# A change to a kernel

A Trainium2 kernel in Tile. Each change is traced through the code before it is run; then its result is given, and at the end why.

## The inputs

From the reference program:

~~~python
kernel_name = 'mk_adj_preln_d2_adj_512_3d8471'
def setup_inputs(seed: int = 0):
    np.random.seed(seed)
    _w = jnp.asarray
    def _rec_inputs():
        import jax
        import jax.numpy as jnp
        _gk = jax.random.key(seed)
        x = -0.0003929 + 0.9999 * jax.random.normal(jax.random.fold_in(_gk, 1), (64, 256, 512), jnp.float32)
        _a = jax.random.bernoulli(jax.random.fold_in(_gk, 2), 0.0625, (256, 256))
        _a = jnp.logical_or(_a, jnp.swapaxes(_a, -1, -2))
        _a = jnp.logical_or(_a, jnp.eye(256, dtype=bool))
        _af = _a.astype(jnp.float32)
        _af = _af * jax.random.uniform(jax.random.fold_in(_gk, 3), (256, 256), jnp.float32, 0.05, 1)
        adj = _af
        return x, adj
    x, adj = _rec_inputs()
    def _L0_gnn_setup():
        import jax, jax.numpy as jnp
        import numpy as np
        B, N, D, O = (8, 4096, 512, 512)
        key = jax.random.key(seed)
        k1, k2, k3, k4 = jax.random.split(key, 4)
        x = jax.random.normal(k1, (B, N, D), dtype=jnp.float32)
        adj = jax.random.uniform(k2, (N, N), dtype=jnp.float32)
        weight = jax.random.normal(k3, (D, O), dtype=jnp.float32) * 0.02
        bias = jax.random.normal(k4, (O,), dtype=jnp.float32) * 0.02
        return {'x': x, 'adj': adj, 'weight': weight, 'bias': bias}
    _L0_gnn_all = _L0_gnn_setup()
    _L0_gnn_in = {k: v for k, v in _L0_gnn_all.items() if k in ('weight', 'bias', )}
    del _L0_gnn_all
    def _L1_gnn_setup():
        import jax, jax.numpy as jnp
        import numpy as np
        B, N, D, H = (4, 2048, 512, 8)
        HD = D // H
        key = jax.random.key(seed)
        ks = jax.random.split(key, 10)
        x = jax.random.normal(ks[0], (B, N, D), dtype=jnp.float32)
        adj = (jax.random.uniform(ks[1], (N, N)) < 0.1).astype(jnp.float32)
        s = 1.0 / np.sqrt(D)
        Wq = jax.random.normal(ks[2], (D, D), dtype=jnp.float32) * s
        Wk = jax.random.normal(ks[3], (D, D), dtype=jnp.float32) * s
        Wv = jax.random.normal(ks[4], (D, D), dtype=jnp.float32) * s
        Wo = jax.random.normal(ks[5], (D, D), dtype=jnp.float32) * s
        bq = jnp.zeros((D,), jnp.float32)
        bk = jnp.zeros((D,), jnp.float32)
        bv = jnp.zeros((D,), jnp.float32)
        bo = jnp.zeros((D,), jnp.float32)
        return {'x': x, 'adj': adj, 'Wq': Wq, 'bq': bq, 'Wk': Wk, 'bk': bk, 'Wv': Wv, 'bv': bv, 'Wo': Wo, 'bo': bo}
    _L1_gnn_all = _L1_gnn_setup()
    _L1_gnn_in = {k: v for k, v in _L1_gnn_all.items() if k in ('Wq', 'bq', 'Wk', 'bk', 'Wv', 'bv', 'Wo', 'bo', )}
    del _L1_gnn_all
    return {
        "x": x,
        "adj": adj,
        "L0_gnn_weight": _L0_gnn_in["weight"],
        "L0_gnn_bias": _L0_gnn_in["bias"],
        "L1_gnn_Wq": _L1_gnn_in["Wq"],
        "L1_gnn_bq": _L1_gnn_in["bq"],
        "L1_gnn_Wk": _L1_gnn_in["Wk"],
        "L1_gnn_bk": _L1_gnn_in["bk"],
        "L1_gnn_Wv": _L1_gnn_in["Wv"],
        "L1_gnn_bv": _L1_gnn_in["bv"],
        "L1_gnn_Wo": _L1_gnn_in["Wo"],
        "L1_gnn_bo": _L1_gnn_in["bo"],
    }
~~~

## The kernel

This version passes the check below. Parts that the changes do not touch are left out, as marked.

~~~python
from contextlib import ExitStack
import concourse.bass as bass
import concourse.tile as tile
from concourse import mybir
from concourse.masks import make_identity
from concourse._compat import with_exitstack
F32 = mybir.dt.float32
I32 = mybir.dt.int32
AF = mybir.ActivationFunctionType
ALU = mybir.AluOpType
AX = mybir.AxisListType
P = 128
# ... lines 13 to 41 left out
def general_path(tc, x, adj, w0, b0, wq, bq, wk, bk, wv, bv, wo, bo, out):
    nc = tc.nc
    B, N, D = x.shape
    H, HD = 8, D // 8
    DC, NT, HP = D // P, N // P, H // 2
    with ExitStack() as ctx:
# ... lines 48 to 50 left out
        small = ctx.enter_context(tc.tile_pool(name="g_small", bufs=2))
        psum = ctx.enter_context(tc.tile_pool(name="g_psum", bufs=1, space=bass.MemoryType.PSUM))
# ... lines 53 to 69 left out
        pa = psum.tile([P, NT, N], F32, tag="mm", name="g_pa", bufs=2)
# ... lines 71 to 78 left out
        def body(i):
            xt = act.tile([P, NT, D], F32, name="g_xt")
# ... lines 81 to 86 left out
            for t in range(NT):
                nc.scalar.activation(h[:, t, :], xt[:, t, :], AF.Relu, bias=nb[:, t:t + 1], scale=rs[:, t:t + 1])
            nc.gpsimd.tensor_tensor(xt, xt, b0_r[:, None, :].to_broadcast([P, NT, D]), op=ALU.add)
            yT = act.tile([P, DC, N], F32, name="g_yT")
            for d in range(DC):
                ps = psum.tile([P, N], F32, tag="mm", name=f"g_py{d}", bufs=2)
# ... lines 93 to 95 left out
                nc.scalar.copy(yT[:, d, :], ps)
            x1 = act.tile([P, NT, D], F32, name="g_x1")
            mv = small.tile([P, NT, 2], F32, name="g_mv1")
            for t in range(NT):
                ps = psum.tile([P, D], F32, tag="mm", name=f"g_pw{t}", bufs=2)
                for d in range(DC):
                    nc.tensor.matmul(ps, yT[:, d, t * P:(t + 1) * P], w0_sb[:, d, :],
                                     start=(d == 0), stop=(d == DC - 1))
                nc.vector.tensor_tensor(x1[:, t, :], ps, xt[:, t, :], op=ALU.add)
                moments(nc, small, mv, t, x1[:, t, :], "g1")
            rs, nb = norm_scales(nc, small, mhalf, mv, "g1")
            h1T = act.tile([P, DC, N], F32, name="g_h1T")
            for t in range(NT):
                h1 = act.tile([P, D], F32, name="g_h1")
                nc.scalar.activation(h1, x1[:, t, :], AF.Relu, bias=nb[:, t:t + 1], scale=rs[:, t:t + 1])
                ps = psum.tile([P, DC, P], F32, tag="mm", name=f"g_ph{t}", bufs=2)
                for d in range(DC):
                    nc.tensor.transpose(ps[:, d, :], h1[:, d * P:(d + 1) * P], ident)
                nc.vector.tensor_copy(h1T[:, :, t * P:(t + 1) * P], ps)
            nc.gpsimd.tensor_tensor(x1, x1, bo_r[:, None, :].to_broadcast([P, NT, D]), op=ALU.add)
            qk = []
            for w, bias, n in ((wq_sb, bq_c, "q"), (wk_sb, bk_c, "k")):
                o = act.tile([P, HP, N], F32, name=f"g_{n}T")
                for m in range(HP):
                    ps = psum.tile([P, N], F32, tag="mm", name=f"g_p{n}{m}", bufs=2)
                    for d in range(DC):
                        nc.tensor.matmul(ps, w[:, d, m * P:(m + 1) * P], h1T[:, d, :],
                                         start=(d == 0), stop=(d == DC - 1))
                    nc.scalar.activation(o[:, m, :], ps, AF.Identity, bias=bias[:, m:m + 1])
                qk.append(o)
            v = act.tile([P, NT, D], F32, name="g_v")
            for t in range(NT):
                ps = psum.tile([P, D], F32, tag="mm", name=f"g_pv{t}", bufs=2)
                for d in range(DC):
                    nc.tensor.matmul(ps, h1T[:, d, t * P:(t + 1) * P], wv_sb[:, d, :],
                                     start=(d == 0), stop=(d == DC - 1))
                nc.vector.tensor_tensor(v[:, t, :], ps, bv_r, op=ALU.add)
            oT = act.tile([P, HP, N], F32, name="g_oT")
            for hp in range(HP):
# ... lines 135 to 141 left out
                nc.vector.scalar_tensor_tensor(a.rearrange("p (j t) m -> p j (t m)", j=2), ps, SCALE, mask_b,
                                               op0=ALU.mult, op1=ALU.add)
                nmax = small.tile([P, 2 * NT], F32, name="g_nmax")
                nc.vector.tensor_reduce(nmax, a, AX.X, ALU.max, negate=True)
                den = small.tile([P, 2 * NT], F32, name="g_den")
                for i4 in range(2 * NT):
                    nc.scalar.activation(a[:, i4, :], a[:, i4, :], AF.Exp, bias=nmax[:, i4:i4 + 1],
                                         accum_out=den[:, i4:i4 + 1])
                rden = small.tile([P, 2 * NT], F32, name="g_rden")
                nc.vector.reciprocal(rden, den)
                for i4 in range(2 * NT):
                    nc.gpsimd.tensor_scalar(a[:, i4, :], a[:, i4, :], rden[:, i4:i4 + 1], None, op0=ALU.mult)
                po = psum.tile([P, N], F32, tag="po", name=f"g_po{hp}")
                aT = att.tile([P, 2, NT, N], F32, tag="aT", name=f"g_aT{hp}")
                for j in range(2):
                    ps = psum.tile([P, NT, N], F32, tag="mm", name=f"g_tr{hp}{j}", bufs=2)
# ... lines 158 to 161 left out
                    nc.scalar.copy(aT[:, j], ps)
# ... lines 163 to 166 left out
            for t in range(NT):
                ps = psum.tile([P, D], F32, tag="mm", name=f"g_pp{t}", bufs=2)
# ... lines 169 to 171 left out
                nc.vector.tensor_tensor(x1[:, t, :], ps, x1[:, t, :], op=ALU.add)
# ... lines 173 to 192 left out
):
    nc = tc.nc
    B, N, D = x.shape
    H, HD = 8, D // 8
    DC = D // P
    NT = N // P
    GB = 2
    T = GB * NT
    GN = GB * N
    NG = B // GB
    HQ = 2
    HF = D // 2
    assert (N, D, HD, GN) == (256, 512, 64, 512)
    keep = ctx.enter_context(tc.tile_pool(name="keep", bufs=1))
    stats = keep.tile([P, 2, NG * HQ], F32, name="stats")
# ... lines 208 to 211 left out
    xpool = main.enter_context(tc.tile_pool(name="x", bufs=4))
    act = main.enter_context(tc.tile_pool(name="act", bufs=1))
    tmp = main.enter_context(tc.tile_pool(name="tmp", bufs=3))
    small = main.enter_context(tc.tile_pool(name="small", bufs=4))
    psum = main.enter_context(tc.tile_pool(name="psum", bufs=1, space=bass.MemoryType.PSUM))
    main.enter_context(tc.manual_schedule())
    free_banks, bank_of = list(range(8)), {}
    def bank(shape, name):
        i = free_banks.pop(0)
        t = psum.tile(shape, F32, tag=f"bank{i}", name=name)
        bank_of[id(t)] = (i, t)
        return t
    def give(t):
        free_banks.append(bank_of.pop(id(t))[0])
    clock, later, entered = [0], [], [0]
    def after(delay, fn, *args):
        entered[0] += 1
        later.append((clock[0] + delay, entered[0], fn, args))
    def tick():
# ... lines 231 to 233 left out
        for _, _, fn, args in due:
            fn(*args)
    X, H0, Q, K, V, OT = {}, {}, {}, {}, {}, {}
# ... lines 237 to 239 left out
    def blocks_of(xt, i, k):
        return xt[32 * i:32 * i + 32, k * NT:(k + 1) * NT, :]
    def load(g):
        X[g] = xpool.tile([P, T, D], F32, tag="x", name=f"x_{g}")
        for k in range(GB):
            for i in range(NI):
                nc.sync.dma_start(blocks_of(X[g], i, k), by_block(x[g * GB + k], i))
    def quarter(xt, i, k):
        return xt[:, k * NT:(k + 1) * NT, i * HF:(i + 1) * HF]
    X1 = [dram.tile([GB, N, D], F32, name=f"residual_{g}") for g in range(NG)]
    HT = [dram.tile([P, DC, NI, GB, N // NI], F32, name=f"hidden_{g}") for g in range(NG)]
    load(0)
    adj_r = tmp.tile([P, NT, N], F32, tag="u", name="adj_r")
# ... lines 253 to 263 left out
    def turn_adjacency():
        adj_p = tmp.tile([P, NT, N], F32, tag="u", name="adj_p")
# ... lines 266 to 268 left out
        pa = bank([P, NT, N], "pa")
        for t in range(NT):
            for u in range(NT):
                nc.tensor.transpose(pa[:, t, u * P:(u + 1) * P],
                                    adj_p[:, u, t * P:(t + 1) * P], ident)
        nc.vector.tensor_copy(adjT, pa)
        give(pa)
# ... lines 276 to 278 left out
    top_b = top[:, None, :].to_broadcast([P, 2 * NT, N])
    def masks():
        adj_sb = tmp.tile([P, NT, N], F32, tag="u", name="adj_sb")
        nc.sync.dma_start(adj_sb, adj.rearrange("(t p) m -> p t m", p=P))
        yield
        pm = bank([P, NT, N], "pm")
# ... lines 285 to 287 left out
        nc.vector.tensor_scalar(maskT, pm, -1.0, 1.0, op0=ALU.mult, op1=ALU.add)
        give(pm)
        yield
        nc.vector.tensor_scalar(maskT, maskT, MASKED, None, op0=ALU.mult)
        yield
        nc.vector.tensor_scalar(adj_sb, adj_sb, -1.0, 1.0, op0=ALU.mult, op1=ALU.add)
        yield
        nc.vector.tensor_scalar(adj_sb, adj_sb, MASKED, None, op0=ALU.mult)
        yield
        rowmax = small.tile([P, NT], F32, tag="rowmax", name="rowmax", bufs=1)
        nc.vector.tensor_reduce(rowmax, adj_sb, AX.X, ALU.max)
        spread = tmp.tile([P, NT, P], F32, tag="u", name="spread")
        nc.vector.tensor_copy(spread, rowmax[:, :, None].to_broadcast([P, NT, P]))
        yield
        pt = bank([P, N], "pt")
        for t in range(NT):
            nc.tensor.transpose(pt[:, t * P:(t + 1) * P], spread[:, t, :], ident)
        nc.vector.tensor_copy(top, pt)
        give(pt)
    L1 = {}
    def load_layer1(n):
        w, bias = {"q": (wq, bq), "k": (wk, bk), "v": (wv, bv), "o": (wo, bo)}[n]
        if n in "qk":
            L1[n] = load_weight(nc, const, w, f"w{n}_sb"), load_column(nc, const, bias, f"b{n}_c")
        elif n == "v":
            L1[n] = load_weight(nc, const, w, "wv_sb"), None
        else:
            bv_c = const.tile([P, DC], F32, name="bv_c")
            wo_sb = const.tile([P, DC, D], F32, name="wo_sb")
# ... lines 317 to 322 left out
            L1[n] = wo_sb, load_row(nc.sync, const, bias, "bo_r"), bv_c
    def out_bias():
        wo_sb, bo_r, bv_c = L1["o"]
        bvb = tmp.tile([P, DC, P], F32, tag="u", name="bvb")
        nc.vector.tensor_copy(bvb, bv_c[:, :, None].to_broadcast([P, DC, P]))
        yield
        ps = bank([P, D], "pbo")
        for d in range(DC):
            nc.tensor.matmul(ps, bvb[:, d, :], wo_sb[:, d, :], start=(d == 0), stop=(d == DC - 1))
        nc.vector.tensor_tensor(bo_r, ps, bo_r, op=ALU.add)
        give(ps)
    W = {}
    def weight_sums(eng, w, n, spread=None):
        def part(i, j):
            return w[:, 2 * j:2 * j + 2, i * HF:(i + 1) * HF]
        s = {m: const.tile([P, 2, HF], F32, name=f"w{n}_{m}") for m in ("s1", "s2", "s4")}
        ops = ((s["s1"], part(1, 0), part(1, 1), ALU.add), (s["s2"], s["s1"], part(0, 0), ALU.subtract),
               (part(1, 0), part(0, 0), part(1, 0), ALU.subtract), (s["s4"], part(0, 1), s["s2"], ALU.subtract))
        for i, (o, p, q, op) in enumerate(ops):
            todo = lambda o=o, p=p, q=q, op=op: eng.tensor_tensor(o, p, q, op=op)
            if spread is None:
                todo()
            else:
                after(spread[i], todo)
        W[n] = dict(s, a11=part(0, 0), a12=part(0, 1), a22=part(1, 1), s3=part(1, 0))
    class Halves:
        def __init__(self, name, tokens, which):
            self.tokens = tokens
            self.t = {n: act.tile([P, 2, N], F32, tag=f"{n}{which}", name=f"{n}_{name}")
                      for n in ("t1", "t2", "t3", "t4")}
        def operand(self, n, c=slice(0, 2)):
            if n[0] == "t":
                return self.t[n][:, c, :]
            j, k = int(n[1]) - 1, int(n[2]) - 1
            return self.tokens[k][:, 2 * j:2 * j + 2, :][:, c, :]
        def sums(self, eng, which=("t1", "t2", "t3", "t4"), c=slice(0, 2)):
            args = {"t1": ("b12", "b11"), "t2": ("b22", "t1"), "t3": ("b22", "b12"), "t4": ("b21", "t2")}
            for n in which:
                p, q = args[n]
                eng.tensor_tensor(self.t[n][:, c, :], self.operand(p, c), self.operand(q, c), op=ALU.subtract)
    def product(ps, s, a, halves, b, by_token, start=True, stop=True):
        for m in range(2):
            for c in range(2):
                w, y = s[a][:, c, :], halves.operand(b, c)
# ... lines 367 to 413 stand in the diff
        for a in ONCE:
# ... lines 415 to 424 stand in the diff
        def __init__(self, x, t):
            self.x, self.t = x, t
        def operand(self, n):
            if n[0] == "t":
                return self.t[..., {"t1": 0, "t3": 1, "t2": 2, "t4": 3}[n], :]
            return self.x[..., int(n[1]) - 1, int(n[2]) - 1, :]
        def sums(self, eng):
            t, op = self.t, ALU.subtract
# ... lines 433 to 503 stand in the diff
        n = T // batches
        h = []
        def scales(i):
            h.append(norm_scales(nc, small, mhalf, mv[:, i * n:(i + 1) * n, :], f"0_{g}_{i}"))
            if i == 0:
                H0[g] = act.tile([P, T, D], F32, tag="h", name=f"h_{g}", bufs=2)
        def relu(t):
            rs, nb = h[t // n]
            nc.scalar.activation(H0[g][:, t, :], xt[:, t, :], AF.Relu,
                                 bias=nb[:, t % n:t % n + 1], scale=rs[:, t % n:t % n + 1])
        def bias(t):
            nc.gpsimd.tensor_tensor(xt[:, t, :], xt[:, t, :], b0_r, op=ALU.add)
        for t in range(T):
            after(moments_at[t], moments, nc, small, mv, t, xt[:, t, :], f"0_{g}")
            if (t + 1) % n == 0:
                after(scales_at[t // n], scales, t // n)
            after(relus_at[t], relu, t)
            after(biases_at[t], bias, t)
    def layer0(g):
        xt, h = X.pop(g), H0.pop(g)
        yT = act.tile([P, DC, GN], F32, tag=f"yT{g % 2}", name=f"yT_{g}")
        halves = Halves(f"y_{g}", [yT[:, :, k * N:(k + 1) * N] for k in range(GB)], g % 2 if g < NG - 1 else 0)
        pss = {}
        def adjacency(d, b):
            if d not in pss:
                pss[d] = bank([P, GN], f"py_{g}_{d}")
            for k in range(NT):
                nc.tensor.matmul(pss[d][:, b * N:(b + 1) * N], h[:, b * NT + k, d * P:(d + 1) * P],
                                 adjT[:, k, :], start=(k == 0), stop=(k == NT - 1))
        if g == 0:
            for d in range(DC):
                adjacency(d, 0)
        for d in range(DC):
            for b in range(1 if g == 0 else 0, GB):
                adjacency(d, b)
# ... lines 539 to 557 stand in the diff
                                     bias=nb[:, t:t + 1], scale=rs[:, t:t + 1])
        def turn(k):
            for t in range(NT):
                nc.vector.transpose(r[:, :, k, t, :], h1[:, k * NT + t, :].rearrange("p (j b) -> p j b", b=32))
        def leave_residual(k):
            for i in range(NI):
                nc.sync.dma_start(by_block(X1[g][k], i), blocks_of(xt, i, k))
        def leave_hidden():
# ... lines 566 to 574 stand in the diff
            if done.count(k) == 2:
                s = slice(k * NT, (k + 1) * NT)
                for t in range(k * NT, (k + 1) * NT):
                    nc.vector.bn_aggr(mv[:, t, :], st[t])
                rs, nb = norm_scales(nc, small, mhalf, mv[:, s, :], f"1_{g}_{k}")
                wait = 2 if g < NG - 1 else 3
                after(wait, relu, k, rs, nb)
                after(1 if len(done) < 4 else 2, leave_residual, k)
# ... lines 583 to 589 stand in the diff
        for k in range(GB):
            nc.sync.dma_start(H1T[g][:, k].rearrange("p d n -> p (d n)").rearrange("p (i n) -> p i n", n=N // NI),
                              HT[g][:, :, :, k, :].rearrange("p d i n -> p (d i) n"))
    def load_residual(g):
        X[g] = xpool.tile([P, T, D], F32, tag="x", name=f"x1_{g}")
# ... lines 595 to 663 stand in the diff
        for c in range(2):
            for b in range(GB):
                ps = [bank([P, NT * N], f"sc_{g}_{qd}_{c}{b}_{j}") for j in range(2)]
                q, k = Q[g][qd, b], K[g][qd, b]
                for kt in range(NT):
                    for j in range(2):
                        nc.tensor.matmul(ps[j][:, kt * N:(kt + 1) * N],
                                         k[j * HD:(j + 1) * HD, c, kt * P:(kt + 1) * P],
                                         q[j * HD:(j + 1) * HD, c, :], start=True, stop=True)
                a = A[c, b] = pair[c][:, b]
                for j in range(2):
# ... lines 675 to 685 stand in the diff
    def key_sum(g, qd, c, b):
        if c + b == 0:
            AS["all"] = act.tile([P, 2, GB, 2, N], F32, tag="h1", name=f"as_{g}_{qd}")
        AS[c, b] = AS["all"][:, c, b]
        a4 = A[c, b].rearrange("p (j k) n -> p j k n", j=2)
        nc.gpsimd.tensor_tensor(AS[c, b], a4[:, :, 0, :], a4[:, :, 1, :], op=ALU.add)
    def attend(g, qd):
        pd = bank([P, GN], f"pden_{g}_{qd}")
        po = [bank([P, GN], f"pav_{g}_{qd}_{f}") for f in range(2)]
        for b in range(GB):
            for h in range(4):
                nc.tensor.matmul(pd[h * 32:(h + 1) * 32, b * N:(b + 1) * N], ones[:, 0:32], AS[h // 2, b][:, h % 2, :],
                                 start=True, stop=True, tile_position=(0, h * 32))
        for b in range(GB):
            v = V[g][qd, b]
            for k in range(NT):
                for f in range(2):
                    for h in range(4):
                        nc.tensor.matmul(po[f][h * 32:(h + 1) * 32, b * N:(b + 1) * N],
                                         v[:, k, h * HD + f * 32:h * HD + f * 32 + 32],
# ... lines 706 to 713 stand in the diff
            nc.vector.reciprocal(rden[:, c * P:(c + 1) * P], den[:, c * P:(c + 1) * P])
        early = 2 if g >= FIRST2 and (g, qd) != (NG - 1, 1) else 4
# ... lines 716 to 738 stand in the diff
    side = [[] for _ in range(NG)]
    mask_steps, bias_steps = masks(), out_bias()
    STEPS = 11
    for i, n in enumerate("qkvo"):
        side[2 + 2 * i].append((load_layer1, n))
        side[4 + 4 * i].append((lambda n: weight_sums(nc.gpsimd, L1[n][0], n, [2 + STEPS * j for j in range(4)]), n))
    for i in range(2):
        side[13 + i].append((lambda: next(bias_steps, None),))
    for i in range(7):
        side[20 + i].append((lambda: next(mask_steps, None),))
# ... lines 749 to 757 left out
    for g in range(NG):
# ... lines 759 to 763 left out
        elif g + 2 < NG:
            ready(g + 2, (1, 4, 7, 8), (9,), (16, 17, 18, 19), (17, 17, 18, 19))
        if g == NG - 2:
            hidden_sums(0, 1, 2, 16, 16)
        steps = layer0(g)
        run(steps, 4)
        if g + 3 < NG:
            load(g + 3)
        if g == NG - 3:
            load_hidden(0)
        if g == NG - 1:
            load_hidden(1)
            break
        run(steps)
    run(queries_keys(0))
# ... lines 779 to 806 stand in the diff
            tick()
            run(values(g + 1))
            if g + 2 < NG:
                hidden_sums(g + 2, 2, 3, 4, 5)
                if g + 2 >= FIRST2:
# ... lines 812 to 817 stand in the diff
    worst = small.tile([P, 1], F32, tag="worst", name="worst", bufs=1)
    nc.vector.tensor_scalar(bad, stats.rearrange("p s i -> p (s i)"), BOUND, None, op0=ALU.is_gt)
    nc.vector.tensor_reduce(worst, bad, AX.X, ALU.max)
    pf = bank([1, 1], "pf")
    nc.tensor.matmul(pf, worst, ones[:, 0:1], start=True, stop=True)
    nc.vector.tensor_copy(flag, pf)
    give(pf)
    run(last)
# ... lines 826 to 832 left out
def kernel(**inputs):
# ... lines 834 to 836 left out
    from concourse import mybir as _mybir
    from concourse.bass_utils import run_bass_kernel_spmd as _run
    nc = _bacc.Bacc("TRN2", target_bir_lowering=False, num_devices=1)
    arrays, args = {}, []
    for name in _INS:
        a = _np.ascontiguousarray(inputs[name])
        arrays[f"in_{name}_dram"] = a
        args.append(nc.dram_tensor(f"in_{name}_dram", a.shape, _mybir.dt.from_np(a.dtype), kind="ExternalInput").ap())
    for i, (shape, dtype) in enumerate(_OUTS):
        dt = _mybir.dt.from_np(_np.dtype(dtype))
        args.append(nc.dram_tensor(f"out_{i}_dram", shape, dt, kind="ExternalOutput").ap())
# ... lines 848 to 852 left out
~~~

## The check

Each version is built for the chip and then run in the instruction-level simulator with its race detector on. The run must end, and the outputs must be finite and agree with the reference within bounds. A version can fail by a data race, a semaphore race, a deadlock, NaN or inf, wrong values, a read of memory that it has not written, or a refusal by the build. The simulator fills memory that was never written with NaN and refuses most reads of bytes that still belong to an earlier tile. Tile gives a tile its slot at its first write; tiles of one tag take their slots in the order in which the code first writes them, while other ready work may be reordered; a deadlock over slots is found when the kernel is built.

## Change 1, to the kernel above

~~~diff
--- before.py
+++ after.py
@@ -367,47 +367,48 @@
                 lhs, rhs = (y[:, m * P:(m + 1) * P], w) if by_token else (w[:, m * P:(m + 1) * P], y)
                 nc.tensor.matmul(ps[:, m, :], lhs, rhs, start=(start and m + c == 0), stop=(c == 1),
                                  skip_group_check=True)
-    def project(s, halves, by_token, name, read, finish, first_half_first=False):
-        def new(n):
-            return bank([P, 2, N], f"{name}{n}")
-        pa = new("a")
+    def project(s, halves, by_token, name, place, first, done=None):
+        def put(ps, i, k):
+            first(place(i, k), ps, i)
+        def more(ps, i, k):
+            o = place(i, k)
+            add(o, ps, o)
+        def complete(i, k):
+            if done:
+                done(i, k)
+        pa = bank([P, 2, N], f"{name}a")
         product(pa, s, "a11", halves, "b11", by_token, stop=False)
-        u1 = read(pa, 1)
-        yield
-        if first_half_first:
-            pc = new("c")
-            product(pc, s, "s1", halves, "t1", by_token, stop=False)
-            c22 = read(pc, 0)
-            yield
-        pb = new("b")
+        put(pa, 0, 0)
+        yield
+        pc = bank([P, 2, N], f"{name}c")
+        product(pc, s, "s3", halves, "t3", by_token, stop=False)
+        put(pc, 1, 1)
+        yield
+        product(pa, s, "s2", halves, "t2", by_token, start=False, stop=False)
+        put(pa, 1, 0)
+        yield
+        pb = bank([P, 2, N], f"{name}b")
         product(pb, s, "a12", halves, "b21", by_token)
-        finish(pb, u1, 0, 0)
+        more(pb, 0, 0)
         give(pb)
-        yield
-        product(pa, s, "s2", halves, "t2", by_token, start=False, stop=False)
-        u2 = read(pa, 2)
-        yield
-        if not first_half_first:
-            pc = new("c")
-            product(pc, s, "s1", halves, "t1", by_token, stop=False)
-            c22 = read(pc, 0)
-            yield
-        product(pa, s, "s3", halves, "t3", by_token, start=False)
-        u3 = read(pa, 3)
-        finish(pa, c22, 1, 1)
+        complete(0, 0)
+        yield
+        product(pa, s, "s1", halves, "t1", by_token, start=False, stop=False)
+        more(pa, 1, 1)
+        complete(1, 1)
+        yield
+        product(pc, s, "a22", halves, "t4", by_token, start=False)
+        more(pc, 1, 0)
+        give(pc)
+        complete(1, 0)
+        yield
+        product(pa, s, "s4", halves, "b22", by_token, start=False)
+        put(pa, 0, 1)
         give(pa)
-        yield
-        pd = new("d")
-        product(pd, s, "a22", halves, "t4", by_token)
-        finish(pd, u3, 1, 0)
-        give(pd)
-        yield
-        product(pc, s, "s4", halves, "b22", by_token, start=False)
-        finish(pc, u2, 0, 1)
-        give(pc)
+        complete(0, 1)
         yield
     ONCE = {"a12": "b21", "a22": "t4", "s4": "b22"}
-    FIRST2 = 4
+    FIRST2 = 2
     W2, spare = {}, []
     def block_sums(n):
         todo = []
@@ -415,10 +416,10 @@
             w = W[n][a]
             def part(i, j):
                 return w[:, j, i * P:(i + 1) * P]
-            s1, s2, s3, s4 = (spare.pop(0) for _ in range(4))
-            W2[n, a] = dict(a11=part(0, 0), a12=part(0, 1), a22=part(1, 1), s1=s1, s2=s2, s3=s3, s4=s4)
+            s1, s2, s4 = (spare.pop(0) for _ in range(3))
+            W2[n, a] = dict(a11=part(0, 0), a12=part(0, 1), a22=part(1, 1), s1=s1, s2=s2, s3=part(1, 0), s4=s4)
             for o, p, q, op in ((s1, part(1, 0), part(1, 1), ALU.add), (s2, s1, part(0, 0), ALU.subtract),
-                                (s3, part(0, 0), part(1, 0), ALU.subtract), (s4, part(0, 1), s2, ALU.subtract)):
+                                (part(1, 0), part(0, 0), part(1, 0), ALU.subtract), (s4, part(0, 1), s2, ALU.subtract)):
                 todo.append((nc.gpsimd.tensor_tensor, o, p, q, op))
         return todo
     class Blocks:
@@ -433,71 +434,126 @@
             eng.tensor_tensor(t[..., 0:2, :], self.x[..., :, 1, :], self.x[..., 0, :, :], op=op)
             eng.tensor_tensor(t[..., 2, :], self.operand("b22"), t[..., 0, :], op=op)
             eng.tensor_tensor(t[..., 3, :], self.operand("b21"), t[..., 2, :], op=op)
-    def product2(own, shared, s, x, by_token, fresh):
-        q = own.rearrange("p m (n k) -> p (m n) k", k=P)
-        c11, c12, c21, c22 = (q[:, i, :] for i in ((0, 2, 1, 3) if by_token else (0, 1, 2, 3)))
-        for o, a, b, start in ((shared[:, 0, :], "a11", "b11", True), (shared[:, 1, :], "s2", "t2", False),
-                               (shared[:, 2, :], "s3", "t3", False),
-                               (c22 if fresh else shared[:, 3, :], "s1", "t1", fresh),
-                               (c11, "a12", "b21", False), (c12, "s4", "b22", False), (c21, "a22", "t4", False)):
-            lhs, rhs = s[a], x.operand(b)
-            if by_token:
-                lhs, rhs = rhs, lhs
-            nc.tensor.matmul(o, lhs, rhs, start=start, stop=True, skip_group_check=True)
-    def finish2(o, own, shared, u, by_token, fresh):
-        def quarters(t):
-            return t.rearrange("p m (n k) -> p (m n) k", k=P)
-        def spread(i, n):
-            return shared[:, i:i + 1, :].to_broadcast([P, n, P])
-        q = quarters(o)
-        lower = q[:, 1::2, :] if by_token else q[:, 2:4, :]
-        right = q[:, 2:4, :] if by_token else q[:, 1::2, :]
-        return [(o, own, u), (q, spread(0, 4), q), (q[:, 1:4, :], spread(1, 3), q[:, 1:4, :]),
-                (lower, spread(2, 2), lower),
-                (right[:, 0, :], quarters(own)[:, 3, :], right[:, 0, :]) if fresh else (right, spread(3, 2), right)]
-    def project2(n, halves, blocks, by_token, name, read, target):
+    def project2(n, halves, blocks, by_token, name, place, first, done=None, add_up=False):
         s = W[n]
-        def new(i):
-            return bank([P, 2, N], f"{name}{i}")
-        def once(own, a, i, k, u, fresh):
-            shared = bank([P, 4, P], f"{name}r")
-            product2(own, shared, W2[n, a], blocks[ONCE[a]], by_token, fresh)
-            return own, shared, finish2(target(i, k), own, shared, u, by_token, fresh)
-        def finish_all(*products):
-            for ops in zip(*(ops for _, _, ops in products)):
-                for op in ops:
-                    add(*op)
-            for own, shared, _ in products:
-                give(own)
-                give(shared)
-        pa = new("a")
+        def part(t, i, k):
+            m, h = (k, i) if by_token else (i, k)
+            t = t if m is None else t[:, m:m + 1, :]
+            return t.rearrange("p m (h j) -> p (m h) j", j=P) if h is None else t[:, :, h * P:(h + 1) * P]
+        class Inner:
+            def __init__(self, a, i, k, own, shared, fresh):
+                self.w, self.x, self.own = W2[n, a], blocks[ONCE[a]], own
+                self.sum, self.r, self.fresh = shared[:, 0:1, :], shared[:, 1:2, :], fresh
+                self.o = place(i, k)
+            def mm(self, o, a, b, start=False):
+                lhs, rhs = self.w[a], self.x.operand(b)
+                if by_token:
+                    lhs, rhs = rhs, lhs
+                nc.tensor.matmul(o[:, 0, :], lhs, rhs, start=start, stop=True, skip_group_check=True)
+            def add(self, src, i, k):
+                o = part(self.o, i, k)
+                add(o, src.to_broadcast([P, o.shape[1], P]), o)
+            def u1(self, start):
+                self.mm(self.sum, "a11", "b11", start)
+            def only(self, i, k):
+                self.mm(part(self.own, i, k), *{(0, 0): ("a12", "b21"), (0, 1): ("s4", "b22"), (1, 0): ("a22", "t4")}[i, k],
+                        start=self.fresh)
+                self.fresh = False
+            def u2(self):
+                self.mm(self.sum, "s2", "t2")
+            def s3t3(self, start=False):
+                self.mm(self.r, "s3", "t3", start)
+            def u3(self):
+                self.mm(self.sum, "s1", "t1")
+        def put(ps, i, k):
+            first(place(i, k), ps, i)
+        def more(ps, i, k):
+            o = place(i, k)
+            add(o, ps, o)
+        def complete(i, k):
+            if done:
+                done(i, k)
+        pa = bank([P, 2, N], f"{name}a")
         product(pa, s, "a11", halves, "b11", by_token, stop=False)
-        u1 = read(pa, 1)
-        yield
-        pc = new("c")
-        product(pc, s, "s1", halves, "t1", by_token, stop=False)
-        c22 = read(pc, 0)
+        put(pa, 0, 0)
+        yield
+        pc = bank([P, 2, N], f"{name}c")
+        product(pc, s, "s3", halves, "t3", by_token, stop=False)
+        put(pc, 1, 1)
         yield
         product(pa, s, "s2", halves, "t2", by_token, start=False, stop=False)
-        u2 = read(pa, 2)
-        yield
-        c12 = once(pc, "s4", 0, 1, u2, False)
-        yield
-        c11 = once(new("b"), "a12", 0, 0, u1, True)
-        finish_all(c12, c11)
-        yield
-        product(pa, s, "s3", halves, "t3", by_token, start=False)
-        u3 = read(pa, 3)
-        add(target(1, 1), pa, c22)
+        put(pa, 1, 0)
+        yield
+        pb, px = bank([P, 2, N], f"{name}b"), bank([P, 4, P], f"{name}x")
+        p2 = Inner("a12", 0, 0, pb, px[:, 0:2, :], True)
+        p4 = Inner("a22", 1, 0, pc, px[:, 2:4, :], False)
+        p2.u1(True)
+        p2.add(p2.sum, 0, 0)
+        for i, k in ((0, 0), (0, 1), (1, 0)):
+            p2.only(i, k)
+        p4.u1(False)
+        p4.add(p4.sum, 0, 0)
+        p4.only(0, 0)
+        yield
+        product(pa, s, "s1", halves, "t1", by_token, start=False, stop=False)
+        more(pa, 1, 1)
+        complete(1, 1)
+        yield
+        py = bank([P, 2, P], f"{name}y")
+        p3 = Inner("s4", 0, 1, pa, py, False)
+        def begin(src, i, k):
+            o = part(p3.o, i, k)
+            first(o, src, 0, None if by_token else i)
+        p3.u1(True)
+        if add_up:
+            p3.add(p3.sum, 0, 0)
+        else:
+            begin(p3.sum, 0, 0)
+            begin(part(pa, 1, 1), 1, 1)
+        p4.only(0, 1)
+        p4.only(1, 0)
+        for p in (p2, p4):
+            p.u2()
+            p.add(p.sum, 1, 0)
+            p.s3t3()
+            p.add(p.r, 1, None)
+        yield
+        p3.only(1, 0)
+        p3.only(0, 0)
+        p3.only(0, 1)
+        if not add_up:
+            begin(part(pa, 1, 0), 1, 0)
+            begin(part(pa, 0, 1), 0, 1)
+        p3.u2()
+        p3.add(p3.sum, 1, 0)
+        if add_up:
+            more(pa, 0, 1)
+        else:
+            p3.add(part(pa, 0, 0), 0, 0)
         give(pa)
-        yield
-        finish_all(once(new("d"), "a22", 1, 0, u3, True))
-        yield
-    def partial(name, n):
-        return tmp.tile([P, 2, N], F32, tag="u", name=f"u{n}_{name}")
+        for m, n in ((0, N), (1, P)) if add_up else ((slice(0, 3), P),):
+            o, u = (t if add_up else t.rearrange("p m (h j) -> p (m h) j", j=P) for t in (place(0, 0), pb))
+            add(o[:, m, 0:n], u[:, m, 0:n], o[:, m, 0:n])
+        give(pb)
+        more(pc, 1, 0)
+        give(pc)
+        for p in (p2, p4):
+            p.u3()
+            p.add(p.sum, None, 1)
+        give(px)
+        complete(0, 0)
+        complete(1, 0)
+        p3.s3t3()
+        p3.add(p3.r, 1, None)
+        p3.u3()
+        p3.add(p3.sum, None, 1)
+        give(py)
+        complete(0, 1)
+        yield
     def add(o, ps, u):
         nc.vector.tensor_tensor(o, ps, u, op=ALU.add)
-    RESIDUAL = {0: (1, 1), 1: (0, 0), 2: (0, 1), 3: (1, 0)}
+    def add_to(o, ps, i):
+        add(o, ps, o)
     def ready(g, moments_at, scales_at, relus_at, biases_at, batches=1):
         xt = X[g]
         mv = small.tile([P, T, 2], F32, tag="mv", name=f"mv0_{g}")
@@ -539,19 +595,15 @@
             ps = pss.pop(d)
             nc.scalar.copy(yT[:, d, :], ps)
             give(ps)
-            if d >= 2:
-                halves.sums(nc.gpsimd, ("t1", "t2"), d - 2)
+            halves.sums(nc.gpsimd, ("t1",) if d < 2 else ("t3", "t2"), d % 2)
             if d == 3:
-                halves.sums(nc.gpsimd, ("t3", "t4"))
+                halves.sums(nc.gpsimd, ("t4",))
             yield
         mv = small.tile([P, T, 2], F32, tag="mv", name=f"mv1_{g}")
         st = [small.tile([P, 2, nc.vector.BN_STATS_DIM], F32, tag="st1", name=f"st1_{g}_{t}", bufs=8) for t in range(T)]
         h1 = act.tile([P, T, D], F32, tag="h1", name=f"h1_{g}")
         r = act.tile([P, DC * NI, GB, NT, 32], F32, tag="r", name=f"r_{g}")
         done = []
-        def read(ps, n):
-            o = quarter(xt, *RESIDUAL[n])
-            add(o, ps, o)
         def relu(k, rs, nb):
             for t in range(NT):
                 nc.scalar.activation(h1[:, k * NT + t, :], xt[:, k * NT + t, :], AF.Relu,
@@ -566,9 +618,8 @@
             dst = HT[g].rearrange("(j f) d i k n -> i f d j (k n)", f=32)
             for i in range(NI):
                 nc.sync.dma_start(dst[i], r[32 * i:32 * i + 32].rearrange("p (d j) k t b -> p d j (k t b)", j=NI))
-        def finish(ps, u, i, k):
+        def finished(i, k):
             o = quarter(xt, i, k)
-            add(o, ps, o)
             for t in range(NT):
                 nc.vector.bn_stats(st[k * NT + t][:, i, :], o[:, t, :])
             done.append(k)
@@ -583,7 +634,7 @@
                 after(wait + 1, turn, k)
                 if len(done) == 4:
                     after(wait + 2, leave_hidden)
-        yield from project(W["0"], halves, True, f"w_{g}", read, finish)
+        yield from project(W["0"], halves, True, f"w_{g}", lambda i, k: quarter(xt, i, k), add_to, finished)
     H1T, HH, HO = {}, {}, {}
     def load_hidden(g):
         H1T[g] = xpool.tile([P, GB, DC, N], F32, tag="x", name=f"h1T_{g}")
@@ -595,69 +646,74 @@
         nc.sync.dma_start(X[g], X1[g].rearrange("k (t p) d -> p (k t) d", p=P))
     def hidden_sums(g, *steps):
         HH[g] = Halves(f"h_{g}", [H1T[g][:, k] for k in range(GB)], 0 if g else 1)
-        for step, n in zip(steps, ("t1", "t2", "t3", "t4")):
+        for step, n in zip(steps, ("t3", "t1", "t2", "t4")):
             after(step, HH[g].sums, nc.gpsimd, (n,))
-    H2 = {}
+    H2, O2 = {}, {}
     def block_hidden(g, step):
         t = act.tile([P, GB, 4, P], F32, tag="t2", name=f"t2_{g}")
         t4 = act.tile([P, 4, P], F32, tag="t24", name=f"t24_{g}")
         x = H1T[g][:, :, 2:4, :].rearrange("p k c (n j) -> p k c n j", j=P)
+        H2[g] = block_sums_of(x, t, HH[g], t4, nc.gpsimd, step)
+    def block_outputs(g, eng, step):
+        x = OT[g][:, 2:4, :].rearrange("p c (k n j) -> p k c n j", k=GB, j=P)
+        if g < NG - 1:
+            t4 = act.tile([P, 4, P], F32, tag="t24o", name=f"t24o_{g}")
+            t = AS["rest"][:, 2:4, :].rearrange("p k (q j) -> p k q j", j=P)
+        else:
+            t4 = act.tile([P, 4, P], F32, tag="t24", name=f"t24o_{g}")
+            t = act.tile([P, GB, 4, P], F32, tag="t2", name=f"t2o_{g}")
+        O2[g] = block_sums_of(x, t, HO[g], t4, eng, step)
+    def block_sums_of(x, t, halves, t4, eng, step):
         both = Blocks(x, t)
-        last = Blocks(HH[g].t["t4"].rearrange("p c (n j) -> p c n j", j=P), t4)
-        H2[g] = {f"b2{k + 1}": Blocks(x[:, k], t[:, k]) for k in range(GB)}
-        H2[g]["t4"] = last
-        after(step, both.sums, nc.gpsimd)
-        after(step + 1, last.sums, nc.gpsimd)
+        last = Blocks(halves.t["t4"].rearrange("p c (n j) -> p c n j", j=P), t4)
+        after(step, both.sums, eng)
+        after(step + 1, last.sums, eng)
+        return {"b21": Blocks(x[:, 0], t[:, 0]), "b22": Blocks(x[:, 1], t[:, 1]), "t4": last}
     def queries_keys(g):
         for n, store in (("q", Q), ("k", K)):
             store[g] = {}
             bias = L1[n][1]
-            def read(ps, m):
-                u = partial(f"{n}_{g}", m)
-                for c in range(2):
-                    f = 2 * (m in (0, 3)) + c
-                    nc.scalar.activation(u[:, c, :], ps[:, c, :], AF.Identity, bias=bias[:, f:f + 1])
-                return u
-            def target(i, k):
-                o = store[g][i, k] = act.tile([P, 2, N], F32, tag=f"{n}{i}{k}", name=f"{n}_{g}_{i}{k}")
-                return o
-            def finish(ps, u, i, k):
-                add(target(i, k), ps, u)
+            def first(o, ps, i, m=None):
+                for c in range(2) if m is None else (m,):
+                    to, src = (o[:, c, :], ps[:, c, :]) if m is None else (o, ps)
+                    nc.scalar.activation(to, src, AF.Identity, bias=bias[:, 2 * i + c:2 * i + c + 1])
+            def place(i, k):
+                if (i, k) not in store[g]:
+                    store[g][i, k] = act.tile([P, 2, N], F32, tag=f"{n}{i}{k}", name=f"{n}_{g}_{i}{k}")
+                return store[g][i, k]
             if g < FIRST2:
-                yield from project(W[n], HH[g], False, f"{n}_{g}", read, finish)
+                yield from project(W[n], HH[g], False, f"{n}_{g}", place, first)
             else:
-                yield from project2(n, HH[g], H2[g], False, f"{n}_{g}", read, target)
+                yield from project2(n, HH[g], H2[g], False, f"{n}_{g}", place, first)
     def values(g):
         v = act.tile([P, HQ, GB, NT, HF], F32, tag="yT0", name=f"v_{g}")
         V[g] = {(i, k): v[:, i, k] for i in range(HQ) for k in range(GB)}
-        def read(ps, m):
-            u = partial(f"v_{g}", m)
-            nc.scalar.copy(u, ps)
-            return u
-        def finish(ps, u, i, k):
-            add(V[g][i, k], ps, u)
+        def first(o, ps, i, m=None):
+            nc.scalar.copy(o, ps)
+        def place(i, k):
+            return V[g][i, k]
         if g < FIRST2:
-            yield from project(W["v"], HH.pop(g), True, f"v_{g}", read, finish)
+            yield from project(W["v"], HH.pop(g), True, f"v_{g}", place, first)
         else:
-            yield from project2("v", HH.pop(g), H2.pop(g), True, f"v_{g}", read, lambda i, k: V[g][i, k])
+            yield from project2("v", HH.pop(g), H2.pop(g), True, f"v_{g}", place, first)
     def quarter_of(batch, i):
         return batch.rearrange("(t p) d -> p t d", p=P)[:, :, i * HF:(i + 1) * HF]
     def post(g):
         xt = X.pop(g)
         halves = HO.pop(g)
-        done = []
-        def read(ps, n):
-            o = quarter(xt, *RESIDUAL[n])
-            add(o, ps, o)
-        def finish(ps, u, i, k):
-            o = quarter(xt, i, k)
-            add(o, ps, o)
-            done.append(k)
+        def place(i, k):
+            return quarter(xt, i, k)
+        complete = []
+        def done(i, k):
+            complete.append(k)
             if g == NG - 1:
-                nc.sync.dma_start(quarter_of(out[g * GB + k], i), o)
-            elif done.count(k) == 2:
+                nc.sync.dma_start(quarter_of(out[g * GB + k], i), quarter(xt, i, k))
+            elif complete.count(k) == 2:
                 nc.sync.dma_start(out[g * GB + k].rearrange("(t p) d -> p t d", p=P), xt[:, k * NT:(k + 1) * NT, :])
-        yield from project(W["o"], halves, True, f"o_{g}", read, finish, first_half_first=True)
+        if g < FIRST2:
+            yield from project(W["o"], halves, True, f"o_{g}", place, add_to, done)
+        else:
+            yield from project2("o", halves, O2.pop(g), True, f"o_{g}", place, add_to, done, add_up=True)
     A, AS = {}, {}
     def score(g, qd, sum_delay):
         pair = [act.tile([P, GB, 2 * NT, N], F32, tag="h", name=f"a_{g}_{qd}_{c}", bufs=2) for c in range(2)]
@@ -675,11 +731,11 @@
                     nc.vector.scalar_tensor_tensor(a[:, j * NT:(j + 1) * NT, :].rearrange("p k n -> p (k n)"),
                                                    ps[j], SCALE, maskT_f, op0=ALU.mult, op1=ALU.add)
                     give(ps[j])
-                if g == NG - 1 and c + b == 2:
+                if (g, qd) == (NG - 1, 1) and c + b == 2:
                     after(2, lambda a: nc.vector.tensor_tensor(a, a, top_b, op=ALU.subtract), a)
                 else:
                     nc.gpsimd.tensor_tensor(a, a, top_b, op=ALU.subtract)
-                after(3 + 2 * c + b, exponent, a)
+                after((3, 4, 5, 8 if sum_delay > 3 else 6)[2 * c + b], exponent, a)
                 after(sum_delay + 2 * c + b, key_sum, g, qd, c, b)
     def exponent(a):
         nc.scalar.activation(a, a, AF.Exp)
@@ -706,8 +762,9 @@
                                          A[h // 2, b][:, (h % 2) * NT + k, :],
                                          start=(k == 0), stop=(k == NT - 1), tile_position=(0, h * 32))
         i = g * HQ + qd
-        dens = act.tile([P, 2, GN], F32, tag="yT1", name=f"den_{g}_{qd}")
-        den, rden = dens[:, 0, :], dens[:, 1, :]
+        if i == 0:
+            AS["rest"] = act.tile([P, 4, GN], F32, tag="yT1", name="rest")
+        den, rden = AS["rest"][:, 0, :], AS["rest"][:, 1, :]
         nc.scalar.activation(den, pd, AF.Identity, accum_out=stats[:, 0, i:i + 1])
         give(pd)
         def invert(c):
@@ -716,23 +773,34 @@
         for c in range(early):
             invert(c)
         if qd == 0:
-            OT[g] = act.tile([P, DC, GN], F32, tag="r", name=f"oT_{g}")
-            HO[g] = Halves(f"o_{g}", [OT[g][:, :, k * N:(k + 1) * N] for k in range(GB)], 1)
+            last = g == NG - 1
+            OT[g] = (xpool if last else act).tile([P, DC, GN], F32, tag="x" if last else "r", name=f"oT_{g}")
+            HO[g] = Halves(f"o_{g}", [OT[g][:, :, k * N:(k + 1) * N] for k in range(GB)], 0 if last else 1)
+        def note():
+            nc.scalar.activation(den, rden, AF.Identity, accum_out=stats[:, 1, i:i + 1])
         def divide():
             for c in range(early, 4):
                 invert(c)
             for f in range(2):
                 nc.vector.tensor_tensor(OT[g][:, 2 * qd + f, :], po[f], rden, op=ALU.mult)
                 give(po[f])
-            nc.scalar.activation(den, rden, AF.Identity, accum_out=stats[:, 1, i:i + 1])
-            if g < NG - 2 or qd == 0:
-                HO[g].sums(nc.gpsimd if g < NG - 1 else nc.vector, ("t1",) if qd == 0 else ("t2", "t3", "t4"))
-            elif g == NG - 2:
-                after(9, HO[g].sums, nc.gpsimd, ("t2", "t3", "t4"))
+            if g < NG - 1:
+                after(3, note)
             else:
-                HO[g].sums(nc.vector, ("t2",))
-                after(1, HO[g].sums, nc.vector, ("t3", "t4"))
-        after(1 if g < NG - 1 or qd else 8, divide)
+                note()
+            eng = nc.gpsimd if g < NG - 1 else nc.vector
+            wait = 5 if g == NG - 2 else 0
+            sums = lambda: HO[g].sums(eng, ("t3", "t2", "t4"))
+            if qd == 0:
+                HO[g].sums(eng, ("t1",))
+            else:
+                if wait:
+                    after(wait, sums)
+                else:
+                    sums()
+                if g >= FIRST2:
+                    block_outputs(g, eng, wait + 2)
+        after(1, divide)
     def run(gen, steps=99):
         for _ in zip(range(steps), gen):
             tick()
@@ -779,28 +847,29 @@
     score(0, 0, 12)
     tick()
     run(steps)
-    hidden_sums(1, 1, 2, 8, 9)
+    hidden_sums(1, 1, 2, 6, 7)
     run(values(0))
     for g in range(NG):
         attend(g, 0)
         load_residual(g)
         if g + 2 < NG:
             load_hidden(g + 2)
-        score(g, 1, 5)
+        score(g, 1, 5 if g < NG - 1 else 3)
         tick()
         for t in range(T):
-            after(9 + t, lambda t, xt: nc.gpsimd.tensor_tensor(xt[:, t, :], xt[:, t, :], L1["o"][1], op=ALU.add), t, X[g])
+            after((9 if g < NG - 1 else 4) + t, lambda t, xt: nc.gpsimd.tensor_tensor(xt[:, t, :], xt[:, t, :], L1["o"][1], op=ALU.add), t, X[g])
         if g == 0:
             for n, tag in ((4 * DC, "w0_sb"), (4, "w0_s1"), (4, "w0_s2"), (4, "w0_s4"), (4, "adjT"), (4, "b0_r")):
                 t = const.tile([P, n, P], F32, tag=tag, name=f"spare_{tag}")
                 spare.extend(t[:, i, :] for i in range(n))
-        if g < 3:
-            for i, work in enumerate(block_sums("qkv"[g])):
-                after(4 + i // 2, *work)
+        for n, at in (("q", 7),) if g == 0 else (("k", 1), ("v", 5)) if g == 1 else (("o", 2),) if g == 2 else ():
+            for i, work in enumerate(block_sums(n)):
+                after(at + i // 3, *work)
         if g + 1 < NG:
             run(queries_keys(g + 1))
         else:
-            run(post(g - 1))
+            last = post(g - 1)
+            run(last, 5)
         attend(g, 1)
         if g + 1 < NG:
             score(g + 1, 0, 5)
@@ -812,6 +881,7 @@
                     block_hidden(g + 2, 6)
                 run(post(g))
     tick()
+    run(last)
     last = post(NG - 1)
     run(last, 4)
     bad = tmp.tile([P, 2 * NG * HQ], F32, tag="u", name="bad")
~~~

### Trace

1. Hunks in order.
- `project`: new product order, banks `a`, `c`, `b`; results go to `place(i, k)`. `FIRST2` 4 to 2.
- `block_sums`: three spare blocks per weight; s3 written over `part(1, 0)`.
- `project2`: rewritten around `Inner`; banks a, c, b, x, y; `partial` dropped.
- `layer0`: order of t-sums; `finished` without an add.
- `hidden_sums` order, `block_outputs`, new tag `t24o`, upper half of `AS["rest"]`.
- `queries_keys`, `values`, `post`: new callbacks.
- `score`: delays. `attend`: one persistent `yT1` tile, `OT[31]` in tag `x`, `HO[31]` in set 0, delayed `note`.
- Main loop: `block_sums` timing, `run(last, 5)`, `run(last)` after the loop.

2. Algebra of `project`. P1=a11b11, P2=a12b21, P3=s4b22, P4=a22t4, P5=s1t1, P6=s2t2, P7=s3t3. `put(pa, 0, 0)` gives P1, `put(pc, 1, 1)` P7, `put(pa, 1, 0)` P1+P6. `more(pb, 0, 0)` gives P1+P2. `more(pa, 1, 1)` adds P1+P6+P5 to P7. `pc` then holds P7+P4, so (1,0) becomes P1+P6+P7+P4. `pa` ends with P1+P6+P5+P3 for (0,1). These are the four Winograd results for s3=a11-a21 and t4=b21-t2. Each quarter gets one `put`, so residual and bias enter once; `2 * i + c` matches the output half. Completion order (0,0),(1,1),(1,0),(0,1) equals the old one.

3. PSUM bits in `project`. `start and m + c == 0` clears the whole 2 KiB bank once; the other half then finds clear bits and overwrites, as the Trainium skill states for `first_mm`. Later products use `start=False` and add. Closed.

4. Sums in `layer0`. d=0,1 give t1 columns 0,1 from `yT[:, d]`. d=2 runs t3 and t2 on c=0, needing d=0, d=2 and t1 c=0; d=3 the same for c=1, then t4. All operands exist. `hidden_sums` puts t1 before t2 and t2 before t4.

5. Does the in-place s3 destroy a weight still needed whole? The inner blocks lie in a12, a22 and s4, which `project` uses for g=0 and 1. For q: scheduled at 7 in trip 0, while `queries_keys(1)` still runs `project`. Its q part has seven yields, s4 being the seventh product, so the seventh tick follows every q product. For k and v: trip 1, and `queries_keys(1)`, `values(1)` ended in trip 0. For o: trip 2, and `run(post(g))` for g=1 ended in trip 1. `project2` uses only a11, s3, s2, s1 whole. The order s1, s2, s3, s4 reads `part(1, 0)` before overwriting it.
Readiness: q ends about tick 10 of trip 0; k ends at tick 4 of trip 1, before k's first inner step (q alone takes seven ticks); v ends at tick 8, before `values(2)`; o ends at tick 5 of trip 2. Spare blocks: 16+5*4=36 against 4 letters*3 weights*3=36.

6. Inner algebra. `sum` takes P1, then P6, then P5; `r` takes P7; `own` takes P2, P3, P4 in blocks (0,0),(0,1),(1,0). `add(sum,0,0)`, `add(sum,1,0)`, `add(r,1,None)`, `add(sum,None,1)` give 11: P1+P2; 21: P1+P6+P7+P4; 12: P1+P6+P5+P3; 22: P7+P1+P6+P5. Correct. `part` maps (i,k) to (m,h) when features lead and swaps them for `by_token`, matching `product`.

7. Bits for `Inner`. `p2.u1(True)` clears bank x; `p4.u1(False)` and both `s3t3` then overwrite in distinct columns. In `pb`, the first `only` has `fresh` True, the others overwrite; block (1,1) is never written. Is it read? `slice(0, 3)` of the four blocks, or `(0, N), (1, P)`, excludes it in both orientations. `pc` and `pa` have set bits, so `only` accumulates there. Bank y is cleared by `p3.u1(True)`. PE writes and VectorE or ScalarE reads of one tile's bank are ordered by Tile's bank-level tracking.

8. `place(0, 1)` without `add_up`: `begin` writes (0,0), (1,1), (1,0), (0,1) before any `p3.add` to that block; (0,0) later receives `part(pa, 0, 0)`. `first(o, src, 0, ...)` uses bias column m for i=0. With `add_up`, the residual is already there and `more(pa, 0, 1)` covers all four blocks. `pa` is not touched after `give(pa)`. Rebinding `n` in the final `for m, n` comes after the last `Inner(...)` lookup of `W2[n, a]`. Inside the class, bare `add` resolves to the enclosing function.

9. View legality: `"p m (h j) -> p (m h) j"` on `quarter(xt, i, k)` arises only with m sliced to one row, in `p.add(..., None, 1)` for `post`. A one-row m needs no stride match in principle; whether the builder objects is not printed. The two-row merge is avoided for `add_up`. Vector adds have one PSUM input. Residual risk only.

10. Banks: `project2` peaks at a, c, b, x, y = 5. Trip 31 stops `post(30)` after five yields, holding 4; `attend(31, 1)` takes three more, 7 of 8. `score` needs two while no projection bank is held. Closed.

11. Ticks for keys. With `sum_delay` 5 the last exponent and key sum are both at 8, exponent entered first. `tick()` plus seven yields of `values` gives 8 before the next use. Trip 31: `sum_delay` 3 ends at 6; `tick()` plus `run(last, 5)` gives 6. The tick body is partly left out, but the old pair was also exact: 8 against one tick plus seven yields. The delayed subtraction at 2 precedes exponent 6.

12. Slots. `OT[31]` in `x`: live with X[30] and X[31], three of four; H1T[31] was last read in `values(31)`. `HO[31]` in set 0 follows HH[31], also finished, while HO[30] keeps set 1. `t2`/`t24` are free after `H2.pop(31)`. `rest` follows layer 0's last `yT1`; its halves separate den/rden from the block sums. O2[30] lives in `rest` and `t24o`, and O2[31] uses `t2`, `t24`. For g up to 29, OT[g] in `r` ends with `post(g)` before the next divide. No tile waits for a later reader.

13. Output blocks: `OT[g][:, 2:4, :]` as `p k c n j` gives c the input half and n the token block, as `Blocks.operand` expects. For g=30: divide at tick 1, sums at 6, blocks at 8 and 9; values end at tick 8 and trip 31's `tick()` is 9, before `post(30)`. For g=31: divide at the outer `tick()`, blocks two and three ticks later; the two left yields of `post(30)` and the first of `post(31)` cover that, before the fourth step reads them. `note` reads rden and writes den, for g<31 at three ticks after divide, before the next `attend`.

14. Space: `t24o` adds 2 KiB per partition; the total cannot be formed from the printed lines.

15. Weighing: the riskiest new access is the in-place `part(1, 0)` on q, closed by `("q", 7)` against seven yields of `project`. No fault was found; the remaining risk is the view merge, space and unseen tick lines. The forecast is a pass.

Verdict before the run: it passes the check (chance of passing: 83 in 100).

### Result

The version passed the check. It also gave the right result on a Trainium2 chip.

## Why change 1 passed

A near version deadlocked:

~~~text
DeadlockException: Deadlock detected!
Tile oT_31_21283 (needed by I-21345, InstTensorTensor from kernel.py::779) is waiting for a slot of tag 'r' of pool 'act' (bufs=1); all of that tag's slots are held by oT_30_20861.
Tile as_31_1_21366 (needed by I-21367, InstTensorTensor from kernel.py::742) is waiting for a slot of tag 'h1' of pool 'act' (bufs=1); all of that tag's slots are held by as_31_0_21187.
If the tiles on a line above must be live at the same time, raise bufs= for their tag or give some of them another tag.
  line 912, in kernel: with _tile.TileContext(nc) as tc:
~~~

From that version to this one:

~~~diff
--- before.py
+++ after.py
@@ -656,7 +656,12 @@
         H2[g] = block_sums_of(x, t, HH[g], t4, nc.gpsimd, step)
     def block_outputs(g, eng, step):
-        t4 = act.tile([P, 4, P], F32, tag="t24o", name=f"t24o_{g}")
         x = OT[g][:, 2:4, :].rearrange("p c (k n j) -> p k c n j", k=GB, j=P)
-        O2[g] = block_sums_of(x, AS["rest"][:, 2:4, :].rearrange("p k (q j) -> p k q j", j=P), HO[g], t4, eng, step)
+        if g < NG - 1:
+            t4 = act.tile([P, 4, P], F32, tag="t24o", name=f"t24o_{g}")
+            t = AS["rest"][:, 2:4, :].rearrange("p k (q j) -> p k q j", j=P)
+        else:
+            t4 = act.tile([P, 4, P], F32, tag="t24", name=f"t24o_{g}")
+            t = act.tile([P, GB, 4, P], F32, tag="t2", name=f"t2o_{g}")
+        O2[g] = block_sums_of(x, t, HO[g], t4, eng, step)
     def block_sums_of(x, t, halves, t4, eng, step):
         both = Blocks(x, t)
@@ -731,5 +736,5 @@
                 else:
                     nc.gpsimd.tensor_tensor(a, a, top_b, op=ALU.subtract)
-                after((3, 4, 5, 8)[2 * c + b], exponent, a)
+                after((3, 4, 5, 8 if sum_delay > 3 else 6)[2 * c + b], exponent, a)
                 after(sum_delay + 2 * c + b, key_sum, g, qd, c, b)
     def exponent(a):
@@ -769,6 +774,7 @@
             invert(c)
         if qd == 0:
-            OT[g] = act.tile([P, DC, GN], F32, tag="r", name=f"oT_{g}")
-            HO[g] = Halves(f"o_{g}", [OT[g][:, :, k * N:(k + 1) * N] for k in range(GB)], 1)
+            last = g == NG - 1
+            OT[g] = (xpool if last else act).tile([P, DC, GN], F32, tag="x" if last else "r", name=f"oT_{g}")
+            HO[g] = Halves(f"o_{g}", [OT[g][:, :, k * N:(k + 1) * N] for k in range(GB)], 0 if last else 1)
         def note():
             nc.scalar.activation(den, rden, AF.Identity, accum_out=stats[:, 1, i:i + 1])
@@ -795,5 +801,5 @@
                 if g >= FIRST2:
                     block_outputs(g, eng, wait + 2)
-        after(1 if g < NG - 1 or qd else 3, divide)
+        after(1, divide)
     def run(gen, steps=99):
         for _ in zip(range(steps), gen):
@@ -849,5 +855,5 @@
         if g + 2 < NG:
             load_hidden(g + 2)
-        score(g, 1, 5)
+        score(g, 1, 5 if g < NG - 1 else 3)
         tick()
         for t in range(T):
~~~

The riskiest place is the last trip. `post(30)` is split: `run(last, 5)` precedes `attend(g, 1)`, and `run(last)` follows it. The trip therefore offers 1 + 5 = 6 ticks before that `attend`.

The near version used `score(g, 1, 5)`, which puts the key sums at 5, 6, 7 and 8. At tick 6, `AS[1, 0]` and `AS[1, 1]` still name the `as_31_0` tile, although `as_31_1` was first written at tick 5. `attend(31, 1)` then adds later reads of `as_31_0`. That fits the message's `h1` line (the stale readers are likely; it names only tiles). `5 if g < NG - 1 else 3` gives 3, 4, 5, 6, and `8 if sum_delay > 3 else 6` puts the last exponent at 6, entered before its key sum.

The `r` line is the same kind of fault at another write. The near version's `after(1 if g < NG - 1 or qd else 3, divide)` ran `divide` at tick 3, after two steps of `post(30)`, so `oT_31` needed the one `r` slot while `oT_30` was still to be read by `post(30)`, whose later vector adds sit behind the blocked write. `(xpool if last else act)` puts `oT_31` in `x`, with four slots, beside X[30] and X[31]. `0 if last else 1` keeps `HO[31]` off `HO[30]`'s halves.

The deciding rule comes from the code and message: a one-slot tag cannot be taken while readers of its old tile are issued behind the new tile's write.

The trace in hindsight. Steps 11 and 12 decided it. Step 11 counted `tick()` plus `run(last, 5)` as 6 against a last key sum at 6; step 12 saw `OT[31]` moved to `x` and `HO[31]` to set 0. Recounts agree: seven yields in `project` and in `project2`, 36 spare blocks, 7 of 8 banks. Step 11 rested on the partly left-out `tick` body. The pass settles step 9's doubt about the one-row view merge and step 14's unformed space total. Step 11 did not say what a late key sum would do: a stale `AS[c, b]` read that holds the `h1` slot.

To carry over. When a generator is split around a consumer in a hand-timed schedule, recount the ticks before that consumer against every delayed producer, and check each one-slot tag whose old tile is still read by the part moved later.
